# A change to a kernel

A Trainium2 kernel in raw Bass. Each change is traced through the code before it is run; then its result is given, and at the end why.

## The inputs

From the reference program:

~~~python
kernel_name = 'mk_decoder_preln_d1_seqx_r4_f2b62f'
~~~

The reference program's inputs, by name, type and shape:

~~~text
x: float32 [16, 128, 512]
ctx_2048: float32 [16, 128, 512]
mask_BxS2_ik0: int32 [16, 128]
L0_attn_time_maa_x: float32 [1, 1, 512]
L0_attn_time_maa_w: float32 [1, 1, 512]
L0_attn_time_maa_k: float32 [1, 1, 512]
L0_attn_time_maa_v: float32 [1, 1, 512]
L0_attn_time_maa_r: float32 [1, 1, 512]
L0_attn_time_maa_g: float32 [1, 1, 512]
L0_attn_time_maa_w1: float32 [512, 160]
L0_attn_time_maa_w2: float32 [5, 32, 512]
L0_attn_time_decay: float32 [1, 1, 512]
L0_attn_time_decay_w1: float32 [512, 64]
L0_attn_time_decay_w2: float32 [64, 512]
L0_attn_time_faaaa: float32 [8, 64]
L0_attn_W_r: float32 [512, 512]
L0_attn_W_k: float32 [512, 512]
L0_attn_W_v: float32 [512, 512]
L0_attn_W_g: float32 [512, 512]
L0_attn_W_o: float32 [512, 512]
L0_attn_ln_gamma: float32 [512]
L0_attn_ln_beta: float32 [512]
L0_xattn_Wq: float32 [512, 512]
L0_xattn_bq: float32 [512]
L0_xattn_Wk: float32 [512, 512]
L0_xattn_bk: float32 [512]
L0_xattn_Wv: float32 [512, 512]
L0_xattn_bv: float32 [512]
L0_xattn_Wo: float32 [512, 512]
L0_xattn_bo: float32 [512]
L0_xattn_ln_gamma: float32 [512]
L0_xattn_ln_beta: float32 [512]
L0_xattn_residual_scale: float32 []
L0_ffn_w1: float32 [2048, 512]
L0_ffn_b1: float32 [2048]
L0_ffn_w2: float32 [512, 2048]
L0_ffn_b2: float32 [512]
~~~

## The kernel

This version passes the check below. Parts that the changes do not touch are left out, as marked.

~~~python
from contextlib import ExitStack
import numpy as np
import concourse.bass as bass
from concourse import mybir
F32 = mybir.dt.float32
F32R = mybir.dt.float32r
BF16 = mybir.dt.bfloat16
I32 = mybir.dt.int32
I16 = mybir.dt.int16
ALU = mybir.AluOpType
ACT = mybir.ActivationFunctionType
AX_X = mybir.AxisListType.X
B, T, C = 16, 128, 512
P = 128
NC = C // P
PAIRS = B // 2
H, N = 8, 64
D_MIX, D_DECAY = 32, 64
MIX_ROWS = 3 * D_MIX + 2
LEVELS = [1, 2, 4, 8, 16, 32, 64]
XH, XD = 16, 32
FF = 2048
NF = FF // P
HALF = T // 2
EPS_LN = 1e-5
EPS_WKV = 1e-5 * 8.0 ** 2
LIMIT = 50.0 * float(np.sqrt(XD))
MAGIC = 1.5 * 2.0 ** 23
OFFSET = 16384.0
BYTES = {F32: 4, F32R: 4, I32: 4, BF16: 2}
def reached(item, first):
    return not isinstance(item, int) or item >= first
def wide(ap, shape):
    return ap.to_broadcast(shape)
def product(pe, out, w, x, first, last):
    (wh, wl), (xh, xl) = w, x
    pe.matmul(out, wh, xl, start=first, stop=False)
    pe.matmul(out, wl, xh, start=False, stop=False)
    return pe.matmul(out, wh, xh, start=False, stop=last)
class Space:
    def __init__(self, nc, at):
        self.nc, self.at, self.spots = nc, at, {}
    def put(self, name, shape, dt=F32):
        self.spots[name] = self.at
        t = self.nc.alloc_sbuf_tensor_at(name, shape, dt, offset=self.at)
        self.at += -(-int(np.prod(shape[1:])) * BYTES[dt] // 32) * 32
        return t
    def over(self, name, shape, dt, spot, skip=0):
        return self.nc.alloc_sbuf_tensor_at(name, shape, dt, offset=self.spots[spot] + skip)
def rwkv_parts(nc, a, x_out, persist, space, psum, ctx, late, semaphores):
    sb = space.put
    def sem(name):
        semaphores.append(ctx.enter_context(nc.semaphore("r_" + name)))
        return semaphores[-1]
    def kept(name):
# ... lines 56 to 62 stand in the diff
    PY = sb("PY", [P, NC, 2 * T])
    S = sb("S", [P, NC, 2 * T])
# ... lines 65 to 71 stand in the diff
    beta = sb("beta", [P, NC])
    spare = sb("spare", [P, 9])
    dg = sb("dg", [P, 2 * H])
    sm = sb("sm", [P, 3, 2 * H])
    maa = sb("maa", [P, NC])
    tdec = sb("tdec", [P, NC])
    stf = sb("stf", [P, 2, 6])
    mvf = sb("mvf", [P, 2, 2])
    vef = sb("vef", [P, 2])
    rsf = sb("rsf", [P, 2])
    shf = sb("shift_r", [P, 2])
    w2s = sb("w2s", [MIX_ROWS, 5, C], F32R)
    stack = sb("stack", [MIX_ROWS, 5, 2 * T], F32R)
    a4 = sb("a4", [P, 2 * T])
    sb("free", [P, 4 * T])
    xx = sb("xx", [P, NC, 2 * T])
    xnT = sb("xnT", [P, NC, 2, T + 1])
    xt = sb("xt", [P, 2, C])
    w1 = sb("w1", [P, NC, 5 * D_MIX])
    wd1 = sb("wd1", [P, NC, D_DECAY])
    wch = sb("wch", [P, FF // 4])
    xf = [sb(f"xf{s}", [P, NC, 2 * T]) for s in range(2)]
    for n in "kvg":
# ... lines 95 to 97 left out
    vmean = aw[1][:, 0:NC * H]
# ... lines 99 to 101 left out
    X2, L = (psum["S"][:, n:n + 2, :].rearrange("p j c -> p (j c)") for n in (0, 2))
# ... lines 103 to 123 left out
    A_wide = sem("A_wide")
# ... lines 125 to 128 left out
    g_stacked = sem("g_stacked")
    w2_in = sem("w2_in")
    w2_hi, w2_lo = sem("w2_hi"), sem("w2_lo")
    w2_stacked = kept("w2_stacked")
    ones_ready = sem("ones_ready")
    m_done = sem("m_done")
    mix_ready = sem("mix_ready")
    xf_ready = sem("xf_ready")
    hi_ready = sem("hi_ready")
    lo_ready = sem("lo_ready")
    wd1_done = sem("wd1_done")
    aw_ready = sem("aw_ready")
    wd2_done = sem("wd2_done")
    ew_ready = sem("ew_ready")
    decay_ready = sem("decay_ready")
    g_done, k_done, v_done, r_done = (sem(f"{n}_done") for n in "gkvr")
    g_tanh = sem("g_tanh")
    g_ready, k_ready, v_ready, r_ready = (sem(f"{n}_ready") for n in "gkvr")
    rk_ready = sem("rk_ready")
    bonus_done = sem("bonus_done")
    bonus_ready = sem("bonus_ready")
    level_half = sem("level_half")
    R_up = sem("R_up")
# ... lines 152 to 157 stand in the diff
    v_sums = sem("v_sums")
    v_means = sem("v_means")
    v_centered = sem("v_centered")
    y_squared = sem("y_squared")
    y_sums = sem("y_sums")
    y_var = sem("y_var")
    y_rstd = sem("y_rstd")
    y_scaled = sem("y_scaled")
    z_affine = sem("z_affine")
    z_gated = sem("z_gated")
    y_turned = sem("y_turned")
    zh_ready = sem("zh_ready")
    zl_ready = sem("zl_ready")
    o_done = sem("o_done")
    xr_in = sem("xr_in")
    x1_ready = sem("x1_ready")
    x1_out = sem("x1_out")
    wch_in = sem("wch_in")
    wch_used = sem("wch_used")
# ... lines 177 to 183 stand in the diff
    w2_pieces = ((PY[:, :, :].rearrange("p k t -> p (k t)"), half["v"][0], half["r"][0], 0, 2),
                 (y[:, :, :].rearrange("p b c -> p (b c)"), half["v"][1], half["r"][1], 2, 4),
                 (S[:, :, :].rearrange("p k t -> p (k t)"), half["g"][0], half["g"][1], 4, 5))
    stage = {"k": A_flat, "r": K_flat, "v": A_flat, "g": raw_g[:, :, :].rearrange("p k c -> p (k c)"), "o": A_flat}
    split_order = "krvgo"
    STEPS = len(LEVELS)
    def chunks(t):
        return t.rearrange("p (k c) -> p k c", k=NC)
    def D_all(i):
        at = 2 * NC * T * (i % 2)
        return D[:, at:at + (2 * NC * T >> i)]
    def level_D(i, side):
        return D_all(i).rearrange("p (n two) -> p n two", two=2)[:, :, side]
    def tokens(t, i, side):
# ... lines 198 to 207 stand in the diff
        return t[:, :, :].rearrange("p k (b t) -> p (k b) t", b=2)
    def last_projections(p, q):
        return p is None and q == PAIRS - 1
    def last_levels(q, r):
        return q is None and r == PAIRS - 1
    def run(step):
        for s in range(PAIRS + 3):
            step(*(s - d if 0 <= s - d < PAIRS else None for d in range(4)))
    def sync(sp, x, ffn, done):
        sp.dma_start(xt[:, :, :], x_v[0]).then_inc(x_in, 16)
        sp.dma_start(mhalf[:, :], a["mhalf"]).then_inc(mhalf_in, 16)
        sp.dma_start(ident[:, :], a["ident"]).then_inc(ident_in, 16)
        for raw, _, _, j0, j1 in w2_pieces:
            piece = raw[0:D_MIX, 0:C * (j1 - j0)].rearrange("d (j c) -> d j c", c=C)
            sp.dma_start(piece, a["w2"].rearrange("(j d) c -> d j c", d=D_MIX)[:, j0:j1, :]).then_inc(w2_in, 16)
            sp.dma_start(raw[D_MIX:D_MIX + 1, 0:C * (j1 - j0)].rearrange("d (j c) -> d j c", c=C),
                         a["maar"].rearrange("(d j) c -> d j c", d=1)[:, j0:j1, :]).then_inc(w2_in, 16)
        sp.dma_start(maa[:, :], a["maa"]).then_inc(cload, 16)
        sp.dma_start(w1[:, :, :], a["w1"].rearrange("(k p) f -> p k f", p=P)).then_inc(cload, 16)
        sp.dma_start(wd1[:, :, :], a["wd1"].rearrange("(k p) f -> p k f", p=P)).then_inc(cload_late, 16)
        sp.dma_start(wd2[0:D_DECAY, :], a["wd2"]).then_inc(cload_late, 16)
        sp.dma_start(wd2[D_DECAY:2 * D_DECAY, :], a["wd2"]).then_inc(cload_late, 16)
        sp.dma_start(tdec[:, :], a["tdec"]).then_inc(cload_late, 16)
        sp.dma_start(masks[:, :, :], a["masks"]).then_inc(cload_late, 16)
# ... lines 232 to 234 left out
        def load_part(p, part):
            if p > 0 or part > 0:
                sp.wait_ge(wch_used, 4 * p + part)
            sp.dma_start(wch[:, :], a["wff"][p, :, FF // 4 * part:FF // 4 * (part + 1)]).then_inc(wch_in, 16)
        def step(n, p, q, r):
# ... lines 240 to 242 left out
            if last_projections(p, q):
# ... lines 244 to 248 left out
                x["first"]()
# ... lines 250 to 287 left out
        x["run"](ffn, done)
    def gpsimd(pool, x, ffn):
        for n in "kr":
            pool.dma_start(chunks(stage[n]), weights_v[n]).then_inc(wload[n], 16)
        def step(n, p, q, r):
            if r is not None:
                pool.wait_ge(bonus_ready, r + 1)
                pool.wait_ge(v_ready, r + 1)
                pool.tensor_tensor(PY[:, :, :].rearrange("p k t -> p (k t)").rearrange("p (g n) -> p g n", n=N),
                                   V[:, :, :].rearrange("p b (h n) -> p (b h) n", n=N),
                                   wide(dg[:, :].unsqueeze(2), [P, 2 * H, N]), ALU.mult).then_inc(bonus_v, 1)
                pool.wait_ge(y_var, r + 1)
                pool.tensor_tensor(sm[:, 2, :], sm[:, 1, :], mhalf[:, 0:2 * H], ALU.pow).then_inc(y_rstd, 1)
            if p == 0:
                for i, (_, high, _, j0, j1) in enumerate(w2_pieces):
                    pool.wait_ge(w2_hi, i + 1)
                    rows = high[0:D_MIX, :, :].rearrange("d k t -> d (k t)")[:, 0:C * (j1 - j0)]
                    for at in (0, D_MIX):
                        pool.dma_start(w2s[at:at + D_MIX, j0:j1, :].rearrange("d j c -> d (j c)"), rows).then_inc(w2_stacked, 16)
                    pool.dma_start(w2s[3 * D_MIX + 1:MIX_ROWS, j0:j1, :].rearrange("d j c -> d (j c)"),
                                   high[D_MIX:D_MIX + 1, :, :].rearrange("d k t -> d (k t)")[:, 0:C * (j1 - j0)]).then_inc(w2_stacked, 16)
                for i, (_, _, low, j0, j1) in enumerate(w2_pieces):
# ... lines 310 to 322 left out
    def scalar(act, x, ffn):
        def split_weight(n):
# ... lines 325 to 327 left out
            act.activation(W[n][0][:, :, :], chunks(stage[n]), ACT.Copy).then_inc(wsplit_hi, 1)
        def abs_sum(p, part):
            act.wait_ge(wch_in, 64 * p + 16 * (part + 1))
            at = 4 * p + part
            act.activation(wch[:, :], wch[:, :], ACT.Abs, accum_out=persist["abs_sum"][:, at:at + 1]).then_inc(wch_used, 1)
        def stack_rows(j, at):
            act.activation(stack[at:at + D_MIX, j, :], a4[D_MIX * j:D_MIX * j + D_MIX, :], ACT.Copy).then_inc(stacked, 1)
# ... lines 335 to 341 left out
            for j in range(4):
                stack_rows(j, 0)
        def stack_second(p):
            for j in range(4):
                stack_rows(j, 2 * D_MIX)
        def stack_last(p):
            act.wait_ge(a1_done, p + 1)
            act.wait_ge(stacked, 8 * (p + 1))
            act.wait_ge(a_lo, 4 * p + 1)
            for quarter in range(4):
                act.activation(a4[0:D_MIX, HALF * quarter:HALF * quarter + HALF],
                               X1[D_MIX * quarter:D_MIX * quarter + D_MIX, 2 * T:2 * T + HALF], ACT.Tanh).then_inc(a_tanh, 1)
            act.wait_ge(a_tanh, 5 * (p + 1))
            for at in (0, 2 * D_MIX):
                act.activation(stack[at:at + D_MIX, 4, :], a4[0:D_MIX, :], ACT.Copy).then_inc(g_stacked, 1)
        def hi(p, j):
            n = "wkvgr"[j]
            act.wait_ge(xf_ready, 5 * p + j + 1)
            if p > 0:
                act.wait_ge({"k": k_done, "v": v_done, "g": g_done, "r": r_done}[n], p)
            if n == "r":
                if p > 1:
                    act.wait_ge(o_done, p - 1)
# ... lines 365 to 377 stand in the diff
            f, s_, t_ = p is not None, q is not None, r is not None
            if s_:
                hi(q, 4)
            if t_:
                act.wait_ge(bonus_done, r + 1)
                if r > 0:
                    act.wait_ge(bonus_v, r)
                act.activation(dg[:, :], L[:, 0:2 * H], ACT.Copy).then_inc(bonus_ready, 1)
            if last_levels(q, r):
                x["high_ctx"](0)
                x["high_x"](0)
                act.wait_ge(v_done, PAIRS)
                x["split_weight"]("v")
                act.wait_ge(g_done, PAIRS)
                x["split_weight"]("o")
            if f:
                act.wait_ge(xn_turned, p + 1)
                if p > 0:
                    act.wait_ge(xf_ready, 5 * p)
                else:
                    act.wait_ge(zeroed, 1)
                act.activation(xn_now(), X1[:, :].rearrange("p (g t) -> p g t", t=T), ACT.Copy).then_inc(xnT_ready, 1)
                if first:
                    for i, (raw, high, _, j0, j1) in enumerate(w2_pieces):
                        act.wait_ge(w2_in, 6 * 16)
                        act.activation(high[0:D_MIX + 1, :, :].rearrange("d k t -> d (k t)")[:, 0:C * (j1 - j0)],
                                       raw[0:D_MIX + 1, 0:C * (j1 - j0)], ACT.Copy).then_inc(w2_hi, 1)
# ... lines 405 to 407 left out
            if s_:
# ... lines 409 to 411 left out
                elif q > 1:
                    act.wait_ge(level_half, 2 * STEPS * (q - 1))
                    act.wait_ge(K_up, 12 * (q - 1))
                act.activation(K[:, q % 2, :], X0[:, :], ACT.Copy).then_inc(k_ready, 1)
# ... lines 416 to 419 left out
            if f:
                stack_second(p)
                stack_last(p)
                if first:
# ... lines 424 to 442 left out
            if s_:
                act.wait_ge(r_done, q + 1)
                if q > 0:
                    act.wait_ge(level_half, 2 * STEPS * q)
                act.activation(R[:, :, :].rearrange("p g t -> p (g t)"), X1[:, :], ACT.Copy).then_inc(r_ready, 1)
# ... lines 448 to 452 left out
            if f:
# ... lines 454 to 456 left out
                act.activation(aw[p % 2][:, :], L[:, 0:T], ACT.Tanh).then_inc(aw_ready, 1)
            if s_:
# ... lines 459 to 465 left out
                for k in range(NC):
                    act.activation(D[:, 2 * T * k:2 * T * (k + 1)].rearrange("p (b t) -> p b t", b=2),
                                   X2[:, :].rearrange("p (b k t) -> p k b t", b=2, k=NC)[:, k, :, :], ACT.Exp,
# ... lines 469 to 471 left out
            if s_:
# ... lines 473 to 476 left out
                act.activation(V[:, :, :].rearrange("p b c -> p (b c)"), X0[:, :], ACT.Copy).then_inc(v_ready, 1)
            if t_:
# ... lines 479 to 483 left out
                for k in range(NC):
                    act.activation(z[:, k, :], X2[:, 2 * T * k:2 * T * (k + 1)], ACT.Identity,
# ... lines 486 to 488 left out
            if t_:
# ... lines 490 to 493 left out
                act.activation(half["r"][0][:, :, :], z, ACT.Copy).then_inc(zh_ready, 1)
# ... lines 495 to 511 left out
            if first:
# ... lines 513 to 520 left out
    def tensor(pe, x, ffn):
        def turn(out, in_):
            return pe.transpose(out, in_, ident[:, :])
        def mix(p, j, ps):
            if j == 0:
                if p == 0:
                    pe.wait_ge(w2_stacked, 12 * 16)
                    pe.wait_ge(ones_ready, 1)
                pe.wait_ge(stacked, 8 * p + 5)
                pe.wait_ge(a_lo, 4 * p + 1)
            elif j == 1:
                pe.wait_ge(stacked, 8 * (p + 1))
                pe.wait_ge(a_lo, 4 * (p + 1))
            elif j == 3:
                pe.wait_ge(g_stacked, 3 * (p + 1))
            at = (0, 1, 2, 4, 3)[j]
            for k in range(NC):
                mm = pe.matmul(ps[:, 2 * T * k:2 * T * (k + 1)], w2s[:, at, P * k:P * k + P], stack[:, at, :], start=True, stop=True)
            mm.then_inc(m_done, 1)
        def channel_major(n, ps, m):
            xh, xl = half[n]
            for k in range(NC):
                mm = product(pe, ps[:, 2 * T * m:2 * T * (m + 1)],
                             (W[n][0][:, k, P * m:P * m + P], W[n][1][:, k, P * m:P * m + P]),
                             (xh[:, k, :], xl[:, k, :]), k == 0, k == NC - 1)
            return mm
        def token_major(n, xs, ps, b):
            xh, xl = xs
            for k in range(NC):
                mm = product(pe, ps[:, C * b:C * b + C],
# ... lines 551 to 562 stand in the diff
                pe.wait_ge(k_ready, r + 1)
                pe.wait_ge(r_ready, r + 1)
                pe.wait_ge(bonus_ready, r + 1)
            if i == 1:
                if r > 0:
                    pe.wait_ge(x1_ready, r)
# ... lines 569 to 575 stand in the diff
                    pe.wait_ge(K_up, 12 * r + 2 * i - 1 + part)
# ... lines 577 to 585 stand in the diff
            if t_:
                if r == 0:
                    pe.wait_ge(setup, 5)
                pe.wait_ge(rk_ready, r + 1)
# ... lines 590 to 596 stand in the diff
                                       start=True, stop=True)
                mm.then_inc(bonus_done, 1)
            if f:
                pe.wait_ge(xn_ready, 2 * (p + 1))
                if p > 0:
                    pe.wait_ge(mix_ready, 5 * p)
                for k in range(NC):
                    for b in range(2):
                        mm = turn(X1[:, (2 * k + b) * T:(2 * k + b + 1) * T], xt[:, b, P * k:P * k + P])
                mm.then_inc(xn_turned, 1)
            if s_:
                if q == 0:
                    pe.wait_ge(wsplit_lo, 1)
                else:
                    pe.wait_ge(g_ready, q)
                pe.wait_ge(lo_ready, 4 * q + 1)
                pe.wait_ge(mix_ready, 5 * q + 3)
                channel_major("k", X0, 0)
            last = last_levels(q, r)
            if t_:
                level(r, 0)
            if s_:
                channel_major("k", X0, 1)
# ... lines 620 to 662 left out
            if f:
                pe.wait_ge(a_tanh, 5 * p + 1)
                for k in range(NC):
                    for quarter in range(4):
                        mm = pe.matmul(X1[D_MIX * quarter:D_MIX * quarter + D_MIX, 2 * T:2 * T + HALF], w1[:, k, 4 * D_MIX:5 * D_MIX],
                                       xf[0][:, k, HALF * quarter:HALF * quarter + HALF], start=k == 0, stop=k == NC - 1)
                mm.then_inc(a1_done, 1)
            if t_:
                level(r, 6)
            if last:
                x["k_chunk"](0, 0)
            if f:
                if p == 0:
                    pe.wait_ge(cload_late, 8 * 16)
                if s_:
                    pe.wait_ge(k_ready, q + 1)
                mix(p, 0, X0)
            if s_:
                if f:
                    pe.wait_ge(a_tanh, 5 * (p + 1))
                channel_major("r", X1, 0)
            if f:
                pe.wait_ge(mix_ready, 5 * p + 1)
# ... lines 686 to 697 stand in the diff
                x["k_chunk"](0, 2)
                x["k_chunk"](0, 3)
                x["sum_weights"]()
                x["project_bv"]()
                x["v_rows"](0, 0)
            if f:
                pe.wait_ge(xf_ready, 5 * p + 1)
                for k in range(NC):
                    for b in range(2):
                        mm = pe.matmul(L[D_DECAY * b:D_DECAY * b + D_DECAY, 0:T], wd1[:, k, :],
                                       xf[1][:, k, T * b:T * b + T], start=k == 0, stop=k == NC - 1)
                mm.then_inc(wd1_done, 1)
                pe.wait_ge(mix_ready, 5 * p + 2)
                mix(p, 2, X0)
            if s_:
                pe.wait_ge(aw_ready, q + 1)
                if t_:
                    pe.wait_ge(y_ready, r + 1)
                for k in range(NC):
                    for b in range(2):
                        rows = slice(D_DECAY * b, D_DECAY * b + D_DECAY)
                        mm = pe.matmul(X2[:, C * b + T * k:C * b + T * k + T], wd2[rows, P * k:P * k + P], aw[q % 2][rows, :], start=True, stop=True)
                mm.then_inc(wd2_done, 1)
# ... lines 721 to 735 left out
            if t_:
# ... lines 737 to 739 left out
                for k in range(NC):
                    for b in range(2):
                        mm = turn(X2[:, (2 * k + b) * T:(2 * k + b + 1) * T], y[:, b, P * k:P * k + P])
# ... lines 743 to 757 left out
            if t_:
# ... lines 759 to 761 left out
                for b in range(2):
                    mm = token_major("o", half["r"], X2, b)
# ... lines 764 to 768 left out
    def vector(dve, x, ffn):
# ... lines 770 to 799 left out
                    maa[:, k:k + 1], xnT[:, k, :, 1:T + 1], ALU.mult, ALU.add).then_inc(xxx_ready, 1)
        def mix(p, j):
            dve.wait_ge(m_done, 5 * p + j + 1)
            if j == 0:
                if p > 0:
                    dve.wait_ge(hi_ready, 4 * p)
            elif j == 1:
                dve.wait_ge(a1_done, p + 1)
            elif j == 2:
                dve.wait_ge(wd1_done, p + 1)
            else:
                dve.wait_ge(hi_ready, 4 * p + j - 2)
                dve.wait_ge(lo_ready, 4 * p + j - 2)
            ps = (X0, X0, X0, X1, X1)[j]
            dve.tensor_tensor(xf[(j + 1) % 2][:, :, :].rearrange("p k t -> p (k t)"), ps[:, :],
                              xx[:, :, :].rearrange("p k t -> p (k t)"), ALU.mult).then_inc(mix_ready, 1)
        def xf_sum(p, j):
            dve.wait_ge(mix_ready, 5 * p + j + 1)
            out = xf[(j + 1) % 2]
            dve.tensor_tensor(eights(out), eights(out), xn_now(), ALU.add).then_inc(xf_ready, 1)
        def lo(p, j):
            dve.wait_ge(hi_ready, 4 * p + j)
            xh, xl = half["wkvgr"[j]]
# ... lines 823 to 837 stand in the diff
                dve.wait_ge(level_half, 2 * (STEPS * r + i) + part + 1)
                if i == 0:
                    dve.wait_ge(decay_ready, r + 1)
                    dve.wait_ge(rk_ready, r + 1)
                else:
                    dve.wait_ge(R_up, 12 * r + 2 * i)
                    dve.wait_ge(D_up, 5 * r + i)
                    dve.wait_ge(K_up, 12 * r + 2 * i)
                groups = slice(NC * part, NC * (part + 1))
                right = R[:, groups, :].rearrange("p g (n two m) -> p (g n) two m", two=2, m=m)[:, :, 1, :]
                count = NC * T // (2 * m)
                decay = level_D(i, 0)[:, count * part:count * (part + 1)]
                dve.tensor_tensor(right, right, wide(decay.unsqueeze(2), right.shape), ALU.mult).then_inc(R_up, 1)
                left = K[:, r % 2, NC * T * part:NC * T * (part + 1)].rearrange("p (n two m) -> p n two m", two=2, m=m)[:, :, 0, :]
                late = level_D(i, 1)[:, count * part:count * (part + 1)]
                dve.tensor_tensor(left, left, wide(late.unsqueeze(2), left.shape), ALU.mult).then_inc(K_up, 1)
            if i < 5:
                dve.tensor_tensor(D_all(i + 1), level_D(i, 0), level_D(i, 1), ALU.mult).then_inc(D_up, 1)
                if i > 0:
                    dve.wait_ge(A_part, 5 * r + i)
                elif r > 0:
                    dve.wait_ge(y_done, r)
                if i > 0:
                    absorb(i)
                accept(i)
        heads = [P, 2 * H, N]
        def by_head(t):
            return t[:, :, :].rearrange("p b (h n) -> p (b h) n", n=N)
        def y_front(r):
# ... lines 867 to 870 left out
            dve.tensor_tensor(y[:, :, :].rearrange("p b c -> p (b c)"), X2[:, :], PY[:, :, :].rearrange("p k t -> p (k t)"), ALU.add).then_inc(y_ready, 1)
        def rk(q):
            dve.wait_ge(r_ready, q + 1)
            dve.wait_ge(k_ready, q + 1)
            dve.tensor_tensor(PY[:, :, :].rearrange("p k t -> p (k t)"), X1[:, :], K[:, q % 2, :], ALU.mult).then_inc(rk_ready, 1)
# ... lines 876 to 884 left out
        def y_stats(r):
            dve.wait_ge(y_squared, r + 1)
            dve.tensor_reduce(sm[:, 0, :], ysq.rearrange("p b (h n) -> p (b h) n", n=N), AX_X, ALU.add).then_inc(y_sums, 1)
            dve.wait_ge(y_sums, r + 1)
            dve.tensor_scalar(sm[:, 1, :], sm[:, 0, :], 1.0 / N, EPS_WKV, ALU.mult, ALU.add).then_inc(y_var, 1)
        def y_scale(r):
            dve.wait_ge(y_rstd, r + 1)
            dve.tensor_tensor(by_head(y), by_head(y), wide(sm[:, 2, :].unsqueeze(2), heads), ALU.mult).then_inc(y_scaled, 1)
# ... lines 893 to 896 left out
        def center_v():
            per_head = stage["v"].rearrange("p (g n) -> p g n", n=N)
# ... lines 899 to 901 left out
            dve.tensor_scalar(vmean, vmean, 1.0 / N, None, ALU.mult).then_inc(v_means, 1)
            dve.wait_ge(v_means, 1)
            dve.tensor_tensor(per_head, per_head, wide(vmean.unsqueeze(2), [P, NC * H, N]), ALU.subtract).then_inc(v_centered, 1)
        def prepare():
            dve.wait_ge(cload_late, 8 * 16)
            dve.wait_ge(setup, 1)
            for par in range(2):
                dve.tensor_copy(usel[N * par:N * par + N, :, par], bonus[N * par:N * par + N, :]).then_inc(setup, 1)
            dve.tensor_scalar(gamma[:, :], gamma[:, :], 0.5, None, ALU.mult).then_inc(setup, 1)
            dve.tensor_scalar(beta[:, :], beta[:, :], 0.5, None, ALU.mult).then_inc(setup, 1)
        def step(n, p, q, r):
            first = p == 0
# ... lines 914 to 934 left out
            if f:
                maa_x(p)
                if first:
                    for i, (raw, high, low, j0, j1) in enumerate(w2_pieces):
                        dve.wait_ge(w2_hi, i + 1)
                        cut = slice(0, C * (j1 - j0))
# ... lines 941 to 943 left out
                    dve.tensor_scalar(stack[3 * D_MIX:MIX_ROWS, :, :].rearrange("d j t -> d (j t)"),
                                      wide(ident[3 * D_MIX:MIX_ROWS, 0:1], [2, 5 * 2 * T]), 0.0, 1.0, ALU.mult, ALU.add).then_inc(ones_ready, 1)
# ... lines 946 to 950 left out
            if first:
                split_weight("k")
            if first:
# ... lines 954 to 1012 left out
            if q == 0:
                split_weight("o")
                dve.wait_ge(wsplit_lo, 5)
                dve.memset(A_flat, 0.0).then_inc(zeroed, 1)
# ... lines 1017 to 1028 left out
            if first:
                split_weight("r")
            if t_:
# ... lines 1032 to 1034 left out
                dve.tensor_tensor(flat, flat, X2[:, :], ALU.add).then_inc(x1_ready, 1)
# ... lines 1036 to 1042 left out
def cross_parts(nc, a, x_out, persist, space, psum, ctx, semaphores):
    over = space.over
    small = Space(nc, space.spots["w1"] + 4 * NC * 2 * T)
    sb = small.put
    def sem(name):
        semaphores.append(ctx.enter_context(nc.semaphore("c_" + name)))
        return semaphores[-1]
# ... lines 1050 to 1066 left out
    K = over("Kx", [P, NC, 2 * T], F32, "xgh")
    V = over("Vx", [P, 2, C], F32, "xgl")
    wq = over("wq", [P, PAIRS, FF], BF16, "R")
    o = over("o", [P, NC, 2, T], F32, "R", 8 * FF * 2)
    rec = over("rec", [P, 2, C], F32, "R", 9 * FF * 2)
# ... lines 1072 to 1080 left out
    keep = sb("keep", [P, B], I32)
# ... lines 1082 to 1144 left out
    def sync(sp):
# ... lines 1146 to 1149 left out
        def first():
# ... lines 1151 to 1189 left out
        def finish(f, done):
            for n in range(2, 4):
                step(*(n - s if n >= s else None for s in range(4)))
            for semaphore in done:
# ... lines 1194 to 1203 left out
            f["rows"]()
# ... lines 1205 to 1218 left out
        return {"first": first, "load_weight": load_weight, "constants": constants, "bias_rows": bias_rows, "early": early, "run": finish}
# ... lines 1220 to 1243 left out
    def scalar(act):
        def split_weight(n):
            act.wait_ge(wload[n], 16)
            act.activation(W[n][0][:, :, :], chunks(stage[n]), ACT.Copy).then_inc(wsplit_hi, 1)
        def attend(q, b):
            act.wait_ge(clipped, 2 * q + b + 1)
            e = E[b][:, :, :, :].rearrange("p j k t -> p (j k t)")
            act.activation(e, e, ACT.Exp, scale=float(1.0 / np.sqrt(XD))).then_inc(exps, 1)
        def add_bias(p, ps, bias, out, done, ready):
            act.wait_ge(done, p + 1)
            if reached(p, 1):
                act.wait_ge(scores_done, 2 * p)
            for k in range(NC):
                act.activation(out[:, k, :], ps[:, 2 * T * k:2 * T * (k + 1)], ACT.Identity, bias=bias[:, k:k + 1]).then_inc(ready, 1)
        def high_ctx(p):
# ... lines 1259 to 1261 left out
            act.activation(flat(cs[0]), flat(ct), ACT.Copy).then_inc(ch_ready, 1)
        def high_x(p):
            act.wait_ge(x_turned, p + 1)
            act.activation(flat(xs[0]), PFb[:, :], ACT.Copy).then_inc(xh_ready, 1)
# ... lines 1266 to 1269 left out
        def bias_k(p):
            add_bias(p, PFb, bk, K, k_done, k_ready)
# ... lines 1272 to 1275 left out
        def bias_high():
            act.wait_ge(bias_sum, 1)
            act.activation(bias2[:, :], brow[:, :], ACT.Copy).then_inc(bias_hi, 1)
        def copy_v(p):
# ... lines 1280 to 1282 left out
            act.activation(flat(V), PFa[:, :], ACT.Copy).then_inc(v_ready, 1)
        def copy_delta(r):
# ... lines 1285 to 1287 left out
            act.activation(d[:, :, :], S[:, 0:2, :], ACT.Copy).then_inc(delta, 1)
        def high_out(q):
# ... lines 1290 to 1292 left out
            act.activation(flat(os_[0]), o[:, :, :, :].rearrange("p k b t -> p (k b t)"), ACT.Copy).then_inc(oh_ready, 1)
# ... lines 1294 to 1343 left out
    def tensor(pe):
        def turn(ps, src, signal):
            for k in range(NC):
                for b in range(2):
                    mm = pe.transpose(ps[:, (2 * k + b) * T:(2 * k + b + 1) * T], src[:, b, P * k:P * k + P], ident[:, :])
            mm.then_inc(signal, 1)
        def channel_major(n, x, ps, m, k):
            xh, xl = x
            return product(pe, ps[:, 2 * T * m:2 * T * (m + 1)],
                           (W[n][0][:, k, P * m:P * m + P], W[n][1][:, k, P * m:P * m + P]),
                           (xh[:, k, :], xl[:, k, :]), k == 0, k == NC - 1)
        def add_row(ps):
            pe.matmul(ps, ones2[:, :], bias2[:, :], start=True, stop=False)
# ... lines 1357 to 1362 left out
        def token_major(n, x, ps, b, k, first):
            xh, xl = x
            return product(pe, ps, (xh[:, k, T * b:T * b + T], xl[:, k, T * b:T * b + T]),
                           (W[n][0][:, k, :], W[n][1][:, k, :]), first, k == NC - 1)
        def out_high(ps, b):
            for k in range(NC):
                high = os_[0][:, k, T * b:T * b + T]
                pe.matmul(ps, high, W["o"][1][:, k, :], start=False, stop=False)
                pe.matmul(ps, high, W["o"][0][:, k, :], start=False, stop=False)
        def out_low(ps, b):
            for k in range(NC):
                mm = pe.matmul(ps, os_[1][:, k, T * b:T * b + T], W["o"][0][:, k, :], start=False, stop=k == NC - 1)
# ... lines 1375 to 1387 left out
        def scores(q, b):
# ... lines 1389 to 1395 left out
            for k in range(NC):
                for j in range(4):
                    rows = slice(XD * j, XD * j + XD)
                    mm = pe.matmul(S[:, j, T * k:T * k + T], K[rows, k, T * b:T * b + T], Q[rows, k, T * b:T * b + T],
                                   start=True, stop=True)
            mm.then_inc(scores_done, 1)
        def weigh(q, b):
# ... lines 1403 to 1406 left out
            for k in range(NC):
                for j in range(4):
                    channels = slice(P * k + XD * j, P * k + XD * j + XD)
                    pe.matmul(S[XD * j:XD * j + XD, 2 * b, T * k:T * k + T], V[:, b, channels], E[b][:, j, k, :], start=True, stop=True)
# ... lines 1411 to 1505 left out
    def vector(dve):
# ... lines 1507 to 1524 left out
        def low(p, halves, ps, hi, ready):
            dve.wait_ge(hi, p + 1)
            dve.tensor_tensor(flat(halves[1]), ps, flat(halves[0]).bitcast(F32), ALU.subtract).then_inc(ready, 1)
# ... lines 1528 to 1558 left out
        def last_gain(r):
            dve.wait_ge(d_norm, 2 * (r + 1))
            dve.tensor_tensor(d[:, :, :], d[:, :, :], wide(lng[:, :].unsqueeze(1), [P, 2, C]), ALU.mult).then_inc(d_affine, 1)
        def last_shift(r):
            dve.wait_ge(d_affine, 2 * r + 1)
            dve.tensor_tensor(d[:, :, :], d[:, :, :], wide(lnb[:, :].unsqueeze(1), [P, 2, C]), ALU.add).then_inc(d_affine, 1)
# ... lines 1565 to 1575 left out
        def prepare():
# ... lines 1577 to 1584 left out
            for at in (0, XD):
                dve.tensor_copy(bvw[:, :, at:at + 1], bvc[:, :].unsqueeze(2)).then_inc(bv_wide, 1)
            dve.tensor_scalar(ones2[:, :], wide(mhalf[:, 0:1], [P, T]), -2.0, None, ALU.mult).then_inc(bias_lo, 1)
# ... lines 1588 to 1623 left out
        def lower_bias():
            dve.wait_ge(bias_hi, 1)
            rows = slice(XD, XD + 1)
            dve.tensor_tensor(bias2[rows, :], brow[rows, :], bias2[rows, :].bitcast(F32), ALU.subtract).then_inc(bias_lo, 1)
        def bounds():
# ... lines 1629 to 1632 left out
            for w in range(2):
                for side in range(2):
                    at = PAIRS * side + 4 * w
                    dve.tensor_scalar(persist["bounds"][:, at:at + 4], wide(ws[:, w:w + 1], [P, 4]), 0.5 - side, None, ALU.mult).then_inc(setup, 1)
# ... lines 1637 to 1668 left out
def ffn_parts(nc, a, x_out, persist, space, psum, ctx):
    def sem(name):
        return ctx.enter_context(nc.semaphore("f_" + name))
    sb = Space(nc, space.spots["Wkh"]).put
# ... lines 1673 to 1681 left out
    sb = Space(nc, space.spots["xkh"]).put
# ... lines 1683 to 1685 left out
    sb = Space(nc, space.spots["xnT"]).put
# ... lines 1687 to 1701 left out
    S = psum["S"]
# ... lines 1703 to 1723 left out
    def low_half(t, at, n):
        return t[:, at:at + n].bitcast(BF16).rearrange("p (c two) -> p c two", two=2)[:, :, 0]
# ... lines 1726 to 1729 left out
    def sync(sp):
# ... lines 1731 to 1735 left out
        def rows():
# ... lines 1737 to 1757 left out
        return {"open": open_early, "rows": rows, "step": lambda n: step(*turns(n)), "rest": rest}
    def gpsimd(pool):
        def front(f):
# ... lines 1761 to 1770 left out
            for i in range(3):
# ... lines 1772 to 1775 left out
                pool.tensor_copy(pc[:, 3 * i:3 * i + 3], wide(pr[:, i:i + 1], [P, 3])).then_inc(s_piece, 1)
# ... lines 1777 to 1811 left out
    def scalar(act):
# ... lines 1813 to 1816 left out
        def copy_x(t):
            act.wait_ge(s_x_turned, t + 1)
            act.wait_ge(s_p_turned, t + 1)
            act.activation(xqT[t % 2][:, 0:NC, :], turned(t)[:, 0:NC, :].bitcast(I16), ACT.Copy, bias=-OFFSET).then_inc(s_xT_ready, 1)
            act.activation(xqT[t % 2][:, NC, :], turned(t)[:, NC, :], ACT.Copy).then_inc(s_pT_ready, 1)
        def center(m):
            act.wait_ge(s_gelu, m + 1)
            act.activation(s2[m % 2][:, 1:2], s2[m % 2][:, 0:1], ACT.Copy, scale=-1.0 / FF).then_inc(s_mean, 1)
# ... lines 1825 to 1828 left out
        def copy_h(b):
# ... lines 1830 to 1832 left out
            act.activation(hqT[b % 2][:, :, :], TH[:, :, :].bitcast(I16), ACT.Copy, bias=-OFFSET).then_inc(s_hT_ready, 1)
# ... lines 1834 to 1851 left out
    def tensor(pe):
# ... lines 1853 to 1872 left out
        def product(t):
# ... lines 1874 to 1879 left out
            for n in range(FF // C):
                cols = slice(C * n, C * n + C)
# ... lines 1882 to 1885 left out
        def out(b, part):
            if part == 0:
# ... lines 1888 to 1890 left out
            for k in range(NF // 2 * part, NF // 2 * (part + 1)):
                mm = pe.matmul(O[:, :], hqT[b % 2][:, k, :], w2q[:, k, :], start=k == 0, stop=k == NF - 1)
            if part == 1:
# ... lines 1894 to 1999 left out
def decoder_layer(nc, a, out):
# ... lines 2001 to 2003 left out
    with ExitStack() as ctx:
        projections = ctx.enter_context(nc.psum_tensor("P4", [P, 4, C], F32))
        psum = {"F": projections, "S": ctx.enter_context(nc.psum_tensor("S4", [P, 4, C], F32))}
        for n, at in (("X0", 0), ("X1", 2)):
            psum[n] = projections[:, at:at + 2, :].rearrange("p j c -> p (j c)")
        with ExitStack() as early:
            early_semaphores = []
            first = rwkv_parts(nc, a, out, persist, space, psum, early, ctx, early_semaphores)
            second, persist["wq"] = cross_parts(nc, a, out, persist, space, psum, ctx, [])
        third = ffn_parts(nc, a, out, persist, space, psum, ctx)
        with nc.Block() as block:
            @block.sync
            def _(sp):
                first["sync"](sp, second["sync"](sp), third["sync"](sp), early_semaphores)
            @block.gpsimd
            def _(pool):
                first["gpsimd"](pool, second["gpsimd"](pool), third["gpsimd"](pool))
            @block.scalar
            def _(act):
                first["scalar"](act, second["scalar"](act), third["scalar"](act))
            @block.tensor
            def _(pe):
                first["tensor"](pe, second["tensor"](pe), third["tensor"](pe))
            @block.vector
            def _(dve):
                first["vector"](dve, second["vector"](dve), third["vector"](dve))
def kernel(**inputs):
    import concourse.bacc as bacc
    from concourse.bass_utils import run_bass_kernel_spmd
    def attn(name):
        return np.asarray(inputs["L0_attn_" + name])
# ... lines 2035 to 2045 stand in the diff
        "x": np.asarray(inputs["x"]),
        "ident": np.eye(P, dtype=np.float32),
        "masks": masks,
        "mhalf": np.full((P, 16), -0.5, np.float32),
        "w1": attn("time_maa_w1"),
        "w2": attn("time_maa_w2").reshape(5 * D_MIX, C),
        "wd1": attn("time_decay_w1"),
        "wd2": attn("time_decay_w2"),
        "maa": chunked(attn("time_maa_x"))[:, 0],
        "maar": np.concatenate([attn("time_maa_" + n).reshape(1, C) for n in "wkvrg"]),
        "tdec": chunked(attn("time_decay"))[:, 0],
        "u": attn("time_faaaa").reshape(NC, 2, N).transpose(1, 2, 0).reshape(P, NC),
        "gamma": chunked(attn("ln_gamma"))[:, 0], "beta": chunked(attn("ln_beta"))[:, 0],
        "wff": np.concatenate([w1.T.reshape(NC, P, FF),
                               w2.T.reshape(4, NF // 4, P, C).transpose(0, 2, 1, 3).reshape(4, P, FF)]),
    }
    for n in "rkvgo":
        arrays["W" + n] = attn("W_" + n).T
    def cross(name):
        return np.asarray(inputs["L0_xattn_" + name])
    for n in "qkvo":
        arrays["X" + n] = cross("W" + n).T
    arrays.update({
        "ctx": np.asarray(inputs["ctx_2048"]).reshape(PAIRS, 2, T, NC, P).transpose(0, 4, 3, 1, 2),
        "keep": np.asarray(inputs["mask_BxS2_ik0"]).T,
# ... lines 2071 to 2073 left out
        "b1": np.asarray(inputs["L0_ffn_b1"]), "b2": np.asarray(inputs["L0_ffn_b2"]),
    })
    nc = bacc.Bacc("TRN2", target_bir_lowering=False, num_devices=1)
    arrays = {n: np.ascontiguousarray(v) for n, v in arrays.items()}
# ... lines 2078 to 2082 left out
~~~

## The check

Each version is built for the chip and then run in the instruction-level simulator with its race detector on. The run must end, and the outputs must be finite and agree with the reference within bounds. A version can fail by a data race, a semaphore race, a deadlock, NaN or inf, wrong values, a read of memory that it has not written, or a refusal by the build. The simulator fills memory that was never written with NaN and refuses most reads of bytes that still belong to an earlier tile.

## Change 1, to the kernel above

~~~diff
--- before.py
+++ after.py
@@ -56,7 +56,7 @@
         return late.enter_context(nc.semaphore("r_" + name))
     R = sb("R", [P, 2 * NC, T])
     sb("unused", [P, 2 * NC, T])
-    A = sb("A", [P, 2, 2, NC, T])
+    A = sb("A", [P, 2, 2, 2, NC, HALF])
     K = sb("K", [P, 2, NC * 2 * T])
     D = sb("D", [P, 3 * NC * T])
     V = sb("V", [P, 2, C])
@@ -65,7 +65,7 @@
     y = sb("y", [P, 2, C])
     half = {"r": (sb("xrh", [P, NC, 2 * T], F32R), sb("xrl", [P, NC, 2 * T], F32R))}
     W = {n: (sb(f"W{n}h", [P, NC, C], F32R), sb(f"W{n}l", [P, NC, C], F32R)) for n in "okrvg"}
-    masks = sb("masks", [P, len(LEVELS), HALF], I32)
+    masks = sb("masks", [P, len(LEVELS) - 1, HALF // 2], I32)
     usel = sb("usel", [P, NC, 2])
     bonus = sb("bonus", [P, NC])
     gamma = sb("gamma", [P, NC])
@@ -152,6 +152,7 @@
     K_up = sem("K_up")
     D_up = sem("D_up")
     A_part = sem("A_part")
+    y_begun = sem("y_begun")
     y_done = sem("y_done")
     bonus_v = sem("bonus_v")
     y_ready = sem("y_ready")
@@ -177,7 +178,8 @@
     x_v = a["x"].rearrange("(n b) t c -> n t b c", b=2)
     o_v = x_out.rearrange("(n b) t c -> n t b c", b=2)
     weights_v = {n: a["W" + n].rearrange("(k p) c -> p k c", p=P) for n in "kgvro"}
-    A_flat = A[:, :, :, :, :].rearrange("p a b k t -> p (a b k t)")
+    A_flat = A[:, :, :, :, :, :].rearrange("p w a b k t -> p (w a b k t)")
+    within, across = A[:, 0, :, :, :, :], A[0:HALF, 1, :, :, :, :]
     K_flat = K[:, :, :].rearrange("p s n -> p (s n)")
     ysq = PY[:, :, :].rearrange("p k t -> p (k t)").rearrange("p (b c) -> p b c", b=2)
     z = y[:, :, :].rearrange("p b c -> p (b c)").rearrange("p (k t) -> p k t", k=NC)
@@ -198,10 +200,16 @@
         return t.rearrange("p (n two m) -> p n two m", two=2, m=LEVELS[i])[:, :, side, :]
     def head_rows(par):
         return slice(N * par, N * par + N)
-    def right_tokens(par, g, i):
-        return R[head_rows(par), g, :].rearrange("p (n two m) -> p n two m", two=2, m=LEVELS[i])[:, :, 1, :]
+    def half_rows(side):
+        return slice(HALF * side, HALF * side + HALF)
+    def right_tokens(par, g, side, i):
+        return R[head_rows(par), g, half_rows(side)].rearrange("p (n two m) -> p n two m", two=2, m=LEVELS[i])[:, :, 1, :]
+    def level_banks(i):
+        return (L, X2)[i % 2][:, :].rearrange("p (a c) -> p a c", a=2)[:, :, 0:C // 2]
     def level_ps(i):
-        return (L, X2)[i % 2][:, :].rearrange("p (a b k t) -> p a b k t", a=2, b=2, k=NC)
+        return level_banks(i).rearrange("p a (b k t) -> p a b k t", b=2, k=NC)
+    def last_level_ps():
+        return level_banks(STEPS - 1).rearrange("p a (k t) -> p a k t", k=NC)
     def xn_now():
         return xnT[:, :, :, 1:T + 1].rearrange("p k b t -> p (k b) t")
     def eights(t):
@@ -365,13 +373,16 @@
             act.activation(half[n][0][:, :, :], xf[(j + 1) % 2][:, :, :], ACT.Copy).then_inc(hi_ready, 1)
         def accept_wide(r, i):
             act.wait_ge(level_half, 2 * (STEPS * r + i + 1))
-            if i == 5:
-                act.wait_ge(A_part, 5 * (r + 1))
+            if i == STEPS - 1:
+                for b in range(2):
+                    act.activation(across[:, :, b, :, :], last_level_ps()[half_rows(b), :, :, :], ACT.Copy).then_inc(A_wide, 1)
+                return
+            act.wait_ge(A_part, 5 * (r + 1))
             m = LEVELS[i]
-            for left in range(0, T, 2 * m):
-                rows = slice(left, left + m)
-                out = A[rows, :, :, :, left + m:left + 2 * m].rearrange("p a b k m -> p (a b k) m")
-                got = level_ps(i)[rows, :, :, :, left // 2:left // 2 + m].rearrange("p a b k m -> p (a b k) m")
+            for side in range(2):
+                rows = slice(HALF * side, HALF * side + m)
+                out = within[rows, :, :, :, m:HALF].rearrange("p a b k m -> p a (b k) m")
+                got = level_ps(i)[rows, :, :, :, :].rearrange("p a b k m -> p a (b k) m")
                 act.activation(out, got, ACT.Copy).then_inc(A_wide, 1)
         def step(n, p, q, r):
             first = p == 0
@@ -551,12 +562,24 @@
                              (xh[:, k, T * b:T * b + T], xl[:, k, T * b:T * b + T]),
                              (W[n][0][:, k, :], W[n][1][:, k, :]), k == 0, k == NC - 1)
             return mm
-        def values(b):
+        def within_rows(b, side, h, first, last):
+            rows = half_rows(side)
+            return pe.matmul(X2[rows, C * b + N * h:C * b + N * h + N], within[rows, h % 2, b, h // 2, :],
+                             V[rows, b, N * h:N * h + N], start=first, stop=last, skip_group_check=True)
+        def across_rows(b, h, first, last):
+            return pe.matmul(X2[half_rows(1), C * b + N * h:C * b + N * h + N], across[:, h % 2, b, h // 2, :],
+                             V[half_rows(0), b, N * h:N * h + N], start=first, stop=last, skip_group_check=True)
+        def values(part):
             for h in range(H):
-                for late in range(2):
-                    rows = slice(HALF * late, HALF * late + HALF)
-                    mm = pe.matmul(X2[rows, C * b + N * h:C * b + N * h + N], A[:, h % 2, b, h // 2, rows],
-                                   V[:, b, N * h:N * h + N], start=True, stop=True)
+                if part == 0:
+                    across_rows(0, h, h == 0, False)
+                    within_rows(1, 1, h, h == 0, False)
+                else:
+                    within_rows(0, 1, h, False, h == H - 1)
+                mm = within_rows(part, 0, h, h == 0, h == H - 1)
+            if part == 1:
+                for h in range(H):
+                    mm = across_rows(1, h, False, h == H - 1)
             return mm
         def level(r, i):
             if i == 0:
@@ -569,7 +592,6 @@
             elif i > 1:
                 pe.wait_ge(A_part, 5 * r + i - 1)
             ps = level_ps(i)
-            left = T - LEVELS[i] if LEVELS[i] >= N // 2 else T
             for part in range(2):
                 if i > 0:
                     pe.wait_ge(R_up, 12 * r + 2 * i - 1 + part)
@@ -577,9 +599,16 @@
                 for k in range(NC // 2 * part, NC // 2 * (part + 1)):
                     for b in range(2):
                         g = 2 * k + b
-                        for par in range(2):
-                            mm = pe.matmul(ps[0:left, par, b, k, :], K[head_rows(par), r % 2, T * g:T * g + left],
-                                           right_tokens(par, g, i), start=True, stop=True)
+                        if i == STEPS - 1:
+                            for par in range(2):
+                                mm = pe.matmul(last_level_ps()[half_rows(b), par, k, :], K[head_rows(par), r % 2, T * g:T * g + HALF],
+                                               R[head_rows(par), g, half_rows(1)], start=True, stop=True)
+                            continue
+                        for side in range(2):
+                            for par in range(2):
+                                at = T * g + HALF * side
+                                mm = pe.matmul(ps[half_rows(side), par, b, k, :], K[head_rows(par), r % 2, at:at + HALF],
+                                               right_tokens(par, g, side, i), start=True, stop=True)
                 mm.then_inc(level_half, 1)
         def step(n, p, q, r):
             f, s_, t_ = p is not None, q is not None, r is not None
@@ -590,7 +619,7 @@
                 if r + 1 < PAIRS:
                     pe.wait_ge(aw_ready, r + 2)
                 if r > 0:
-                    pe.wait_ge(A_wide, 3 * r)
+                    pe.wait_ge(A_wide, 4 * r)
                 for b in range(2):
                     for k in range(NC):
                         mm = pe.matmul(L[:, H * b + 2 * k:H * b + 2 * k + 2], PY[:, k, T * b:T * b + T], usel[:, k, :],
@@ -686,12 +715,13 @@
                 mix(p, 1, X0)
             if t_:
                 pe.wait_ge(A_part, 5 * (r + 1))
-                pe.wait_ge(A_wide, 3 * (r + 1))
+                pe.wait_ge(A_wide, 4 * (r + 1))
                 pe.wait_ge(v_ready, r + 1)
-                values(0)
+                values(0).then_inc(y_begun, 1)
             if s_:
                 channel_major("r", X1, 1).then_inc(r_done, 1)
             if t_:
+                pe.wait_ge(y_begun, r + 1)
                 values(1).then_inc(y_done, 1)
             if last:
                 x["k_chunk"](0, 1)
@@ -823,15 +853,15 @@
             dve.tensor_tensor(xl[:, :, :], xf[(j + 1) % 2][:, :, :], xh[:, :, :].bitcast(F32), ALU.subtract).then_inc(lo_ready, 1)
         def accept(i):
             m = LEVELS[i]
-            if i == 0:
-                out = A[:, :, :, :, :].rearrange("p a b k (n two) -> p (a b k) n two", two=2)[:, :, :, 1]
-                got = level_ps(i).rearrange("p a b k n -> p (a b k) n")
-                dve.tensor_tensor(out, got, wide(masks[:, 0, :].bitcast(F32).unsqueeze(1), [P, 4 * NC, HALF]), ALU.mult).then_inc(A_part, 1)
-                return
-            out = A[:, :, :, :, :].rearrange("p a b k (n two m) -> p (a b k) n two m", two=2, m=m)[:, :, :, 1, :]
-            got = level_ps(i).rearrange("p a b k (n m) -> p (a b k) n m", m=m)
-            mask = wide(masks[:, i, :].rearrange("p (n m) -> p n m", m=m).unsqueeze(1), [P, 4 * NC, HALF // m, m])
-            dve.copy_predicated(out, mask, got).then_inc(A_part, 1)
+            for par in range(2):
+                out = within[:, par, :, :, :].rearrange("p b k (n two m) -> p (b k) n two m", two=2, m=m)[:, :, :, 1, :]
+                got = level_ps(i)[:, par, :, :, :].rearrange("p b k (n m) -> p (b k) n m", m=m)
+                mask = wide(masks[:, i, :].rearrange("p (n m) -> p n m", m=m).unsqueeze(1), [P, 2 * NC, HALF // 2 // m, m])
+                if i == 0:
+                    done = dve.tensor_tensor(out, got, mask.bitcast(F32), ALU.mult)
+                else:
+                    done = dve.copy_predicated(out, mask, got)
+            done.then_inc(A_part, 1)
         def level(r, i):
             m = LEVELS[i]
             for part in range(2):
@@ -2035,11 +2065,11 @@
     def chunked(v):
         v = np.asarray(v).reshape(-1, NC, P)
         return np.ascontiguousarray(v.transpose(2, 0, 1))
-    masks = np.zeros((P, len(LEVELS), HALF), np.int32)
-    for i, m in enumerate(LEVELS):
-        for j in range(HALF):
-            start = j // m * 2 * m
-            masks[start:start + m, i, j] = 1
+    masks = np.zeros((P, len(LEVELS) - 1, HALF // 2), np.int32)
+    for i, m in enumerate(LEVELS[:-1]):
+        for j in range(HALF // 2):
+            for start in (j // m * 2 * m, HALF + j // m * 2 * m):
+                masks[start:start + m, i, j] = 1
     masks[:, 0] = masks[:, 0].astype(np.float32).view(np.int32)
     w1, w2 = np.asarray(inputs["L0_ffn_w1"]), np.asarray(inputs["L0_ffn_w2"])
     arrays = {
~~~

### Trace

1. Hunks in order.
- `A` becomes `[P,2,2,2,NC,HALF]`; `masks` becomes `[P,6,32]`.
- New semaphore `y_begun`.
- `A_flat` is re-flattened; new views `within` (w=0) and `across` (w=1, partitions 0:64).
- `half_rows`: a slice; `right_tokens(side)`: a view of `R`; `level_banks`, `level_ps`, `last_level_ps`: views of `L` and `X2`.
- `accept_wide`: ScalarE copies into `within` and `across`, `A_wide` count.
- `values(part)`: accumulation groups in `X2`.
- `level`: new matmul tiles; `left` removed.
- `A_wide` waits 3r to 4r; `y_begun` increment and wait.
- `accept`: two VectorE operations per level, one `A_part` increment.
- Host masks.

2. Space. `A` holds 2·2·2·4·64 = 2048 fp32 per partition, as before (2·2·4·128), so `A_flat` still fits `chunks` as [4,512]. `masks` shrinks from 1792 to 768 bytes, so later spots move down 1024 bytes together. The `over` tensors named on printed lines sit on `R`, `xgh`, `xgl`, none on `masks`. The load of `masks` is still one DMA, which leaves `cload_late` at 8·16.

3. Views. `X2` is banks 0,1 of `S4`, `L` banks 2,3. `level_banks` gives a = bank and columns 0:256. `level_ps` splits 256 as b=2, k=4, t=32. `last_level_ps` splits it as k=4, t=64. Level 6 is even and so uses `L`.

4. Level matmuls, i<6. Output `ps[half_rows(side), par, b, k, :]` is 64 partitions × 32 columns. lhsT `K[head_rows(par), r%2, at:at+64]` gives M=64. rhs holds the 32 right tokens of that half; for i=5, m=32, n=1. Shapes agree. Row tile = 64·par, column tile = 64·side, bank = par. Do two row tiles meet in one bank? The bank follows par, and so does the row tile, so they never do. Every matmul has `start=True, stop=True`. Both sides fill all 128 partitions of columns 0:256, which is what `accept` reads.

5. Level 6. Output partitions `half_rows(b)`, bank par, columns 64k:64k+64; lhsT tokens 0:64 of group g=2k+b, rhs tokens 64:128. The `continue` leaves the b loop with `mm` set, so `level_half` still rises twice per level, 14 per pair.

6. `accept_wide`. i=5: side 0 reads PSUM rows 0:32, side 1 rows 64:96, shape [32,2,8,32], into `within[rows,…,32:64]`. Two increments. i=6: two increments, four per pair. The old count was 2+1 = 3, and both printed waits moved to `4 * r` and `4 * (r + 1)`. The i=6 copy for b=1 reads partitions 64:128 and writes 0:64. ScalarE already shifts partitions in `stack_rows`, and both starts here are multiples of 32 taken from dim 0. Other `A_wide` waits, if any, lie in left-out lines.

7. Write-after-read on `A`. Does pair r+1 overwrite before `values` of pair r ends? VectorE waits `y_done >= r` before `accept(0)`. ScalarE at i=5 waits `A_part >= 5(r+1)`, which follows that. At i=6 it waits `level_half >= 14(r+1)`, raised by a matmul issued after `values(1)` of the previous pair. The Trainium skill, "TensorE: Matmul & The Clock Gate", states that matmuls complete in program order, so `across` is covered.

8. First reads of `A`. `dve.memset(A_flat, 0.0)` zeroes both halves at q==0, before r=0. `within` entries with key ≥ query stay zero: `accept(0)` multiplies odd columns by the mask, which zeroes unmasked rows each pair, and later levels write only masked rows. `across` is fully rewritten each pair for both b.

9. Masks. i=0, j=3: rows 6 and 70, query column 7 of each half. i=4, m=16, j=20: rows 32:48 and 96:112, output column 32+16+4 = 52. Keys lie in the left block of the query's pair, as required.

10. `accept` increments `A_part` only on the par=1 operation. Is the par=0 operation covered? Both run on VectorE, whose queue is a strict FIFO, and the two touch disjoint banks and disjoint `within` columns. The readers are other engines waiting on the later instruction's completion. The count stays 5 per pair. The same-engine order between `accept(i)` and `accept(i+1)` on `within` uses `dve.wait_ge(A_part, 5 * r + i)`, unchanged.

11. `values(0)`, output columns 512b+64h, so bank = b.
- `across_rows(0,h)`: bank 0, partitions 64:128, row tile 0, start at h=0.
- `within_rows(1,1,h)`: bank 1, partitions 64:128, row tile 64, start at h=0.
- `within_rows(0,0,h)`: bank 0, partitions 0:64, row tile 0, start at h=0.
The Trainium skill, "PSUM — Partial Sum Buffer", says a first matmul clears the bits of the whole bank on the quadrants it writes, and a later matmul overwrites where the bit is clear. Each bank × quadrant pair gets exactly one start, at h=0. For h=1..7 the columns are clear and are overwritten. The start of `within_rows(0,0,0)` touches quadrants 0,1 only, which leaves the `across` bits in quadrants 2,3 set. Bank 0 sees only row tile 0 and bank 1 only row tile 64.

12. `values(1)`.
- `within_rows(0,1,h)`, no start: bank 0, partitions 64:128, row tile 64, adds onto the `across` sum.
- `within_rows(1,0,h)`: bank 1, partitions 0:64, row tile 0, start at h=0; it clears quadrants 0,1 only.
- `across_rows(1,h)`, no start: bank 1, partitions 64:128, row tile 0, adds onto `within_rows(1,1)`.
Are the bits preserved in between? `channel_major("r", X1, 1)` writes `P4`, and `mix(p,1,X0)` does too, so `X2` is untouched. All four blocks (b × side) are complete: side 0 is within only, side 1 is within plus across. The `across` lhsT is keys 0:64 × queries 64:128, paired with `V[0:64]`.

13. Row-tile change per bank. The same PSUM page warns that different row tiles writing one bank need software synchronisation. Bank 0 quadrants 2,3 go from row tile 0 to 64, and bank 1 from 64 to 0, between the parts. `values(0).then_inc(y_begun, 1)` sits on the last matmul of part 0, and `pe.wait_ge(y_begun, r + 1)` precedes part 1: values 1 at r=0, 4 at r=3, 8 at r=7, one increment per pair, same engine. Inside part 1, bank 0 has only row tile 64 and bank 1 only row tile 0. Before part 0, the level-5 writes to `X2` are closed by `A_wide >= 4(r+1)`.

14. `L` after level 6: the bonus matmul of the next pair waits `A_wide >= 4r`. The `wd1` matmul into `L[:, 0:T]` follows the `4 * (r + 1)` wait in the same step. How `skip_group_check` is treated by the builder is not printed, and the Trainium skill does not say.

15. Weighing. Counts, shapes, masks and written-bits all close. The riskiest new accesses are the accumulations in `values(1)` from another row tile, closed by `pe.wait_ge(y_begun, r + 1)`. Next comes the par=0 operation in `accept`, which has no increment of its own and rests on VectorE order. The version is expected to pass.

Verdict before the run: it passes the check (chance of passing: 77 in 100).

### Result

The version passed the check.

## Why change 1 passed

A near version failed with a data race:

~~~text
PsumBankConflict: PSUM bank conflict (core 0): PE WRITE(S4) and the earlier PE WRITE(S4) both use PSUM bank 4, partitions 64-95, and nothing orders them: the earlier instruction is PE instruction #646 and engine PE is only synchronized with PE instructions through #608. PSUM collision: two Tensor Engine matmuls from different row tiles (stationary operands at SBUF partitions 0 and 64, tiling mode 64x64) write the same PSUM bank quadrant (partitions 64-127 and 64-127) without ordering. The PE array runs different row tiles of one tiling mode concurrently; on trn2 this is NRT error 1004 (PSUM_COLLISION) at 4 or more fp32 columns per matmul and silently wrong sums at 1-2 columns.
[cut]
~~~

From that version to this one:

~~~diff
--- before.py
+++ after.py
@@ -153,4 +153,5 @@
     D_up = sem("D_up")
     A_part = sem("A_part")
+    y_begun = sem("y_begun")
     y_done = sem("y_done")
     bonus_v = sem("bonus_v")
@@ -717,8 +718,9 @@
                 pe.wait_ge(A_wide, 4 * (r + 1))
                 pe.wait_ge(v_ready, r + 1)
-                values(0)
+                values(0).then_inc(y_begun, 1)
             if s_:
                 channel_major("r", X1, 1).then_inc(r_done, 1)
             if t_:
+                pe.wait_ge(y_begun, r + 1)
                 values(1).then_inc(y_done, 1)
             if last:
~~~

The weakest place is the rewritten `values`, where one bank × quadrant of `X2` takes sums from two row tiles. In part 0, `across_rows(0, h, ...)` writes columns 0:512 of `X2` on partitions 64:128 with its stationary operand `across` at SBUF partition 0. In part 1, `within_rows(0, 1, h, ...)` adds onto the same place from `within[64:128]`, row tile 64. The second bank changes the other way, from 64 to 0.

The rule comes from the Trainium skill, "PSUM — Partial Sum Buffer": different row tiles may not use one bank at the same time, and software must synchronise them. The message agrees. Queue order is not enough.

The near version lacked `values(0).then_inc(y_begun, 1)` and `pe.wait_ge(y_begun, r + 1)`. Its message names `S4`, bank 4, stationary operands at partitions 0 and 64, and output partitions 64-127 for both writes. That fits the first bank of `X2`, likely an `across_rows(0, ...)` (#646) against a `within_rows(0, 1, ...)`; the message does not name the pair by line. The `channel_major("r", X1, 1)` matmuls between the parts did not count as an order.

The increment sits on the last matmul of part 0, and matmuls complete in program order, so the wait covers both banks. Within each part every bank sees one row tile. Behaviour on a chip: not run.

The trace in hindsight. The forecast was right. Step 13 decided it: it found the row-tile change on partitions 64:128 of both `X2` banks and closed it with `pe.wait_ge(y_begun, r + 1)`, the line the near version lacked. Step 12 counts `mix(p, 1, X0)` among the matmuls between the two parts, but it is issued before `values(0)`; its conclusion that `X2` is untouched stands. The result settles, for the builder and simulator, the doubt in step 14 about `skip_group_check`, the par=0 operation without its own increment in step 10, and the partition shift in step 6. Steps 2, 6 and 8 rested partly on left-out lines: the remaining `over` tensors, other `A_wide` waits, and whatever orders the memset of `A_flat` before the first `accept`.

To carry over. When a change makes matmuls with stationary operands at different start partitions write or accumulate into one PSUM bank × quadrant, list the row tile for each bank in issue order. At each change of row tile in one tiling mode, look for an increment on the last earlier matmul and a TensorE wait on it or on work that waited for it, or for an explicit drain.
